# A change to a kernel

A Trainium2 kernel in Tile. Each change is traced through the code before it is run; then its result is given, and at the end why.

## The kernel

This version passes the check below. Lines that stand in the diff are not repeated here, as marked.

~~~python
from contextlib import ExitStack
import concourse.bass as bass
import concourse.tile as tile
from concourse import mybir
from concourse.masks import make_identity
from concourse._compat import with_exitstack
F32 = mybir.dt.float32
AF = mybir.ActivationFunctionType
ALU = mybir.AluOpType
AX = mybir.AxisListType
PSUM = bass.MemoryType.PSUM
# ... lines 12 to 17 stand in the diff
    tc: tile.TileContext,
    x: bass.AP,
    Wq: bass.AP,
    Wk: bass.AP,
    Wv: bass.AP,
    Wp: bass.AP,
    bp: bass.AP,
    rel_table: bass.AP,
    W_r: bass.AP,
    W_k: bass.AP,
    W_v: bass.AP,
    mu_r: bass.AP,
    mu_k: bass.AP,
    out: bass.AP,
):
    nc = tc.nc
    B, T, C = x.shape
    H, _, D = Wq.shape
    P = 128
# ... lines 37 to 54 stand in the diff
    wvT = const.tile([P, NC, C], F32, name="wvT")
    bp_bc = const.tile([P, C], F32, name="bp_bc")
# ... lines 57 to 102 stand in the diff
        nc.vector.tensor_tensor(
            line[:, :, P : P + MAX_REL],
            tab[:, 1 : MAX_REL + 1, :].rearrange("p k h -> p h k"),
            tab[:, 0:1, :].rearrange("p k h -> p h k").to_broadcast([P, H, MAX_REL]),
# ... lines 107 to 402 stand in the diff
    "L0_attn_Wk",
    "L0_attn_Wv",
    "L0_attn_Wp",
    "L0_attn_bp",
    "L0_attn_rel_table",
    "L0_ffn_W_r",
    "L0_ffn_W_k",
    "L0_ffn_W_v",
    "L0_ffn_mu_r",
    "L0_ffn_mu_k",
]
_OUTS = [((8, 1024, 256), "float32")]
def kernel(**inputs):
    import numpy as _np
    import concourse.bacc as _bacc
    import concourse.tile as _tile
    from concourse import mybir as _mybir
    from concourse.bass_utils import run_bass_kernel_spmd as _run
    nc = _bacc.Bacc("TRN2", target_bir_lowering=False, num_devices=1)
    arrays, args = {}, []
    for name in _INS:
        a = _np.ascontiguousarray(inputs[name])
        arrays[f"in_{name}_dram"] = a
        args.append(nc.dram_tensor(f"in_{name}_dram", a.shape, _mybir.dt.from_np(a.dtype), kind="ExternalInput").ap())
    for i, (shape, dtype) in enumerate(_OUTS):
        dt = _mybir.dt.from_np(_np.dtype(dtype))
        args.append(nc.dram_tensor(f"out_{i}_dram", shape, dt, kind="ExternalOutput").ap())
    with _tile.TileContext(nc) as tc:
        tile_attn_ffn_block(tc, *args)
    r = _run(nc, [arrays], core_ids=[0])
    got = tuple(r.results[0][f"out_{i}_dram"] for i in range(len(_OUTS)))
    return got[0]
~~~

## The check

Each version is built for the chip and then run in the instruction-level simulator with its race detector on. The run must end, and the outputs must be finite and agree with the reference within bounds. A version can fail by a data race, a semaphore race, a deadlock, NaN or inf, wrong values, a read of memory that it has not written, or a refusal by the build. The simulator fills memory that was never written with NaN and refuses most reads of bytes that still belong to an earlier tile. Tile gives a tile its slot at its first write; tiles of one tag take their slots in the order in which the code first writes them, while other ready work may be reordered; a deadlock over slots is found when the kernel is built.

## Change 1, to the kernel above

~~~diff
--- before.py
+++ after.py
@@ -12,6 +12,7 @@
 EPS = 1e-5
 MAX_REL = 16
 MASKED = -1e30
+ORDER = (7, 1, 6, 0, 5, 3, 4, 2)
 @with_exitstack
 def tile_attn_ffn_block(
     ctx: ExitStack,
@@ -37,18 +38,19 @@
     NT = T // P
     NC = C // P
     NPAIR = H // 2
-    QB = 512
-    NQB = T // QB
-    TPB = QB // P
+    NCP = NT // 2
+    CT = 2 * P
+    HB = 512
     BW = P + MAX_REL
     WL = P - 1 + BW
+    QD = 32
+    NQ = P // QD
     QSCALE = D**-0.5
+    assert (NT, NC) == (8, 2)
     const = ctx.enter_context(tc.tile_pool(name="const", bufs=1))
+    ctx.enter_context(tc.manual_schedule())
     ident = const.tile([P, P], F32, name="ident")
     make_identity(nc, ident)
-    wq_sb = const.tile([P, NC, H * D], F32, name="wq_sb")
-    wk_sb = const.tile([P, NC, H * D], F32, name="wk_sb")
-    wv_sb = const.tile([P, NC, H * D], F32, name="wv_sb")
     wp_sb = const.tile([P, NPAIR, C], F32, name="wp_sb")
     wrT = const.tile([P, NC, C], F32, name="wrT")
     wkT = const.tile([P, NC, C], F32, name="wkT")
@@ -57,46 +59,80 @@
     mu = const.tile([P, 2, NC], F32, name="mu")
     onem = const.tile([P, 2, NC], F32, name="onem")
     bm = const.tile([P, H, BW], F32, name="bm")
-    mhalf = const.tile([P, NT], F32, name="mhalf")
+    mhalf = const.tile([P, 2], F32, name="mhalf")
     nc.gpsimd.memset(mhalf, -0.5)
-    big = ctx.enter_context(tc.tile_pool(name="big", bufs=1))
     dram = ctx.enter_context(tc.tile_pool(name="dram", bufs=1, space=bass.MemoryType.DRAM))
-    ps_s = ctx.enter_context(tc.tile_pool(name="ps_s", bufs=2, space=PSUM))
-    ps_t = ctx.enter_context(tc.tile_pool(name="ps_t", bufs=2, space=PSUM))
+    ps_l = ctx.enter_context(tc.tile_pool(name="ps_l", bufs=1, space=PSUM))
+    ps_h = ctx.enter_context(tc.tile_pool(name="ps_h", bufs=1, space=PSUM))
     ps_m = ctx.enter_context(tc.tile_pool(name="ps_m", bufs=2, space=PSUM))
-    n_evac = [0]
-    def evac(dst, src):
-        n_evac[0] += 1
-        if n_evac[0] % 2:
-            nc.vector.tensor_copy(dst, src)
-        else:
-            nc.scalar.copy(dst, src)
-    def load_x(b):
-        xb = big.tile([P, NT, C], F32, tag="xb", name=f"xb_{b}", bufs=2)
-        for g in range(NQB):
-            nc.sync.dma_start(
-                xb[:, g * TPB : (g + 1) * TPB, :],
-                x[b, g * QB : (g + 1) * QB, :].rearrange("(n p) c -> p n c", p=P),
+    small = ctx.enter_context(tc.tile_pool(name="small", bufs=4))
+    ins = ctx.enter_context(tc.tile_pool(name="ins", bufs=2))
+    acts = ctx.enter_context(tc.tile_pool(name="acts", bufs=2))
+    def pm_tile(name):
+        return ps_m.tile([P, HB], F32, tag="pm", name=name)
+    def load_rows(b, c, what):
+        t = ins.tile(
+            [P, 2, C], F32, tag=what, name=f"{what}_{b}_{c}", bufs=2 if what == "xin" else 1
+        )
+        nc.sync.dma_start(
+            t, x[b, c * CT : (c + 1) * CT, :].rearrange("(n p) c -> p n c", p=P)
+        )
+        return t
+    def load_weights(pr):
+        res = []
+        for name, w in (("wq", Wq), ("wk", Wk), ("wv", Wv)):
+            t = ins.tile([P, NC, P], F32, tag=name, name=f"{name}_{pr}")
+            for cc in range(NC):
+                nc.sync.dma_start(
+                    t[:, cc, :].rearrange("p (h d) -> p h d", d=D),
+                    w[2 * pr : 2 * pr + 2, cc * P : (cc + 1) * P, :].rearrange("h p d -> p h d"),
+                )
+            res.append(t)
+        return res
+    def norm_stats(src, what):
+        st = small.tile([P, 2, 6], F32, tag="st", name=f"st_{what}")
+        mv = small.tile([P, 2, 2], F32, tag="mv", name=f"mv_{what}")
+        for i in range(2):
+            nc.vector.bn_stats(st[:, i, :], src[:, i, :])
+            nc.vector.bn_aggr(mv[:, i, :], st[:, i, :])
+        ve = small.tile([P, 2], F32, tag="ve", name=f"ve_{what}")
+        nc.vector.tensor_scalar(ve, mv[:, :, 1], EPS, None, ALU.add)
+        rs = small.tile([P, 2], F32, tag="rs", name=f"rs_{what}")
+        nc.gpsimd.tensor_tensor(rs, ve, mhalf, ALU.pow)
+        nb = small.tile([P, 2], F32, tag="nb", name=f"nb_{what}")
+        nc.vector.scalar_tensor_tensor(nb, mv[:, :, 0], -1.0, rs, ALU.mult, ALU.mult)
+        return rs, nb
+    def normed(dst, src, rn):
+        rs, nb = rn
+        for i in range(2):
+            nc.gpsimd.tensor_scalar(
+                dst[:, i, :], src[:, i, :], rs[:, i : i + 1], nb[:, i : i + 1], ALU.mult, ALU.add
             )
-        return xb
-    xb_first = load_x(0)
-    for dst, src in ((wq_sb, Wq), (wk_sb, Wk), (wv_sb, Wv)):
-        for cc in range(NC):
-            nc.sync.dma_start(
-                dst[:, cc, :].rearrange("p (h d) -> p h d", d=D),
-                src[:, cc * P : (cc + 1) * P, :].rearrange("h p d -> p h d"),
-            )
-    nc.sync.dma_start(wp_sb, Wp.rearrange("(k p) c -> p k c", p=P))
-    nc.scalar.dma_start(bp_bc, bp.partition_broadcast(P))
-    for i, m in enumerate((mu_r, mu_k)):
-        nc.scalar.dma_start(mu[:, i, :], m.rearrange("(k p) -> p k", p=P))
-    nc.vector.tensor_scalar(onem, mu, -1.0, 1.0, ALU.mult, ALU.add)
+    def turned(dst, src, what):
+        pm = pm_tile(f"pm_t_{what}")
+        pmv = pm.rearrange("p (c t) -> p c t", c=NC)
+        for k in range(2):
+            for cc in range(NC):
+                nc.tensor.transpose(
+                    pmv[:, cc, k * P : (k + 1) * P], src[:, k, cc * P : (cc + 1) * P], ident
+                )
+        nc.scalar.copy(dst, pmv)
+    first_rows = [load_rows(0, c, "xin") for c in range(2)]
+    first_w = load_weights(0)
     with tc.tile_pool(name="prep", bufs=1) as prep:
         tab = prep.tile([P, MAX_REL + 1, H], F32, name="tab")
         nc.scalar.dma_start(
             tab.rearrange("p k h -> p (k h)"),
             rel_table[0 : MAX_REL + 1, :].rearrange("k h -> (k h)").partition_broadcast(P),
         )
+        raws = []
+        for src in (W_r, W_k, W_v):
+            raw = prep.tile([P, NC, C], F32, tag="raw", name="raw", bufs=3)
+            nc.scalar.dma_start(raw, src.rearrange("(k p) c -> p k c", p=P))
+            raws.append(raw)
+        nc.scalar.dma_start(bp_bc, bp.partition_broadcast(P))
+        for i, m in enumerate((mu_r, mu_k)):
+            nc.scalar.dma_start(mu[:, i, :], m.rearrange("(k p) -> p k", p=P))
         line = prep.tile([P, H, WL], F32, name="line")
         nc.gpsimd.memset(line[:, :, 0:P], 0.0)
         nc.gpsimd.memset(line[:, :, P + MAX_REL : WL], MASKED)
@@ -107,296 +143,395 @@
             ALU.subtract,
         )
         skew = dram.tile([P, H * WL], F32, name="skew")
-        nc.scalar.dma_start(skew, line.rearrange("p h w -> p (h w)"))
+        nc.sync.dma_start(skew, line.rearrange("p h w -> p (h w)"))
         moved = bass.AP(
             tensor=skew.tensor,
             offset=skew.offset + P - 1,
             ap=[[H * WL - 1, P], [WL, H], [1, BW]],
         )
-        nc.scalar.dma_start(bm, moved)
-        for src, dst in ((W_r, wrT), (W_k, wkT), (W_v, wvT)):
-            raw = prep.tile([P, NC, C], F32, tag="raw", name="raw", bufs=2)
-            nc.scalar.dma_start(raw, src.rearrange("(k p) c -> p k c", p=P))
+        nc.sync.dma_start(bm, moved)
+        nc.vector.tensor_scalar(onem, mu, -1.0, 1.0, ALU.mult, ALU.add)
+        for raw, dst, scale in zip(raws, (wrT, wkT, wvT), (1.0, 1.0, 0.5)):
+            pm = pm_tile("pm_w")
+            pmv = pm.rearrange("p (c t) -> p c t", c=NC)
             for cc in range(NC):
-                pt = ps_t.tile([P, QB], F32, tag="pt", name="pt_w")
                 for dd in range(NC):
                     nc.tensor.transpose(
-                        pt[:, dd * P : (dd + 1) * P], raw[:, dd, cc * P : (cc + 1) * P], ident
+                        pmv[:, cc, dd * P : (dd + 1) * P], raw[:, dd, cc * P : (cc + 1) * P], ident
                     )
-                evac(dst[:, cc, :], pt[:, :C])
-    acts = ctx.enter_context(tc.tile_pool(name="acts", bufs=2))
-    small = ctx.enter_context(tc.tile_pool(name="small", bufs=4))
-    def norm_stats(src, n, what):
-        st = small.tile([P, n, 6], F32, tag=f"st{n}", name=f"st_{what}")
-        mv = small.tile([P, n, 2], F32, tag=f"mv{n}", name=f"mv_{what}")
-        for i in range(n):
-            nc.vector.bn_stats(st[:, i, :], src[:, i, :])
-            nc.vector.bn_aggr(mv[:, i, :], st[:, i, :])
-        ve = small.tile([P, n], F32, tag=f"ve{n}", name=f"ve_{what}")
-        nc.vector.tensor_scalar(ve, mv[:, :, 1], EPS, None, ALU.add)
-        rs = small.tile([P, n], F32, tag=f"rs{n}", name=f"rs_{what}")
-        nc.gpsimd.tensor_tensor(rs, ve, mhalf[:, :n], ALU.pow)
-        return mv, rs
-    def normed(dst, src, mv, rs, i):
-        nc.vector.tensor_scalar(
-            dst, src, mv[:, i, 0:1], rs[:, i : i + 1], ALU.subtract, ALU.mult
-        )
-    def transposed(src, dst, off, i0, mv, rs, what):
-        for i in range(i0, i0 + TPB, 2):
-            pt = ps_t.tile([P, QB], F32, tag="pt", name=f"pt_{what}_{i}")
-            ptv = pt.rearrange("p (c t) -> p c t", c=NC)
-            for k in range(2):
-                xn = acts.tile([P, C], F32, tag="xn", name=f"xn_{what}_{i + k}")
-                normed(xn, src[:, i + k, :], mv, rs, i + k - i0)
+            nc.scalar.mul(dst, pmv, scale)
+    nc.sync.dma_start(wp_sb, Wp.rearrange("(k p) c -> p k c", p=P))
+    turnp = ctx.enter_context(tc.tile_pool(name="turnp", bufs=1))
+    turn_l = turnp.tile([P, NT, NQ, 2, 2, QD], F32, name="turn_l")
+    nc.vector.memset(turn_l[:, NT - 1, :, 0, :, :], 0.0)
+    turn_h = turnp.tile([P, NT // 2, NQ, 2, 2, QD], F32, name="turn_h")
+    nc.vector.memset(turn_h[:, 1, :, 0, :, :], 0.0)
+    nc.vector.memset(turn_h[:, 3, :, 0, :, :], 0.0)
+    def stages_in(b, halves):
+        for c in range(NCP):
+            box = {}
+            def s0(c=c, box=box):
+                box["x"] = first_rows[c] if b == 0 and c < 2 else load_rows(b, c, "xin")
+            def s1(c=c, box=box):
+                box["rn"] = norm_stats(box["x"], f"in_{b}_{c}")
+            def s2(c=c, box=box):
+                xn = acts.tile([P, 2, C], F32, tag="xn", name=f"xn_in_{b}_{c}")
+                normed(xn, box["x"], box["rn"])
+                box["xn"] = xn
+            def s3(c=c, box=box):
+                if c % 2 == 0:
+                    halves.append(
+                        acts.tile([P, NC, HB], F32, tag=f"xnT{c // 2}", name=f"xnT_{b}_{c // 2}")
+                    )
+                o = (c % 2) * CT
+                turned(halves[c // 2][:, :, o : o + CT], box["xn"], f"in_{b}_{c}")
+            yield from (s0, s1, s2, s3)
+    def stages_out(b, c, oT, ys):
+        box = {}
+        def s0():
+            box["x"] = load_rows(b, c, "xre")
+            box["ao"] = acts.tile([P, 2, C], F32, tag="ao", name=f"ao_{b}_{c}")
+        def mm(k):
+            def go():
+                pm = pm_tile(f"pm_p_{b}_{c}_{k}")
+                for pr in range(NPAIR):
+                    nc.tensor.matmul(
+                        pm[:, :C],
+                        oT[pr, c][:, k * P : (k + 1) * P],
+                        wp_sb[:, pr, :],
+                        start=(pr == 0),
+                        stop=(pr == NPAIR - 1),
+                    )
+                nc.vector.tensor_tensor(box["ao"][:, k, :], pm[:, :C], bp_bc, ALU.add)
+            return go
+        def s3():
+            box["rn"] = norm_stats(box["ao"], f"ao_{b}_{c}")
+        def s4():
+            y = acts.tile([P, 2, C], F32, tag=f"y{c}", name=f"y_{b}_{c}", bufs=1)
+            normed(y, box["ao"], box["rn"])
+            nc.gpsimd.tensor_tensor(y, y, box["x"], ALU.add)
+            ys[c] = y
+        return [s0, mm(0), mm(1), s3, s4]
+    def stages_ffn(b, c, ys, carry):
+        box = {}
+        def s0():
+            box["rn"] = norm_stats(ys[c], f"y_{b}_{c}")
+        def s1():
+            box["yn"] = acts.tile([P, 2, C], F32, tag="xn", name=f"yn_{b}_{c}")
+            normed(box["yn"], ys[c], box["rn"])
+        def s2():
+            ynT = acts.tile([P, NC, CT + 1], F32, tag="ynT", name=f"ynT_{b}_{c}", bufs=1)
+            if c == 0:
+                nc.gpsimd.memset(ynT[:, :, 0], 0.0)
+            else:
+                nc.gpsimd.tensor_copy(ynT[:, :, 0], carry[0])
+            turned(ynT[:, :, 1 : CT + 1], box["yn"], f"y_{b}_{c}")
+            if c + 1 < NCP:
+                carry[:] = [small.tile([P, NC], F32, tag="carry", name=f"carry_{b}_{c}")]
+                nc.gpsimd.tensor_copy(carry[0], ynT[:, :, CT])
+            box["ynT"] = ynT
+        def mix(w, name):
+            def go():
+                ynT = box["ynT"]
+                t = acts.tile([P, NC, CT], F32, tag=name, name=f"{name}_{b}_{c}", bufs=1)
                 for cc in range(NC):
-                    nc.tensor.transpose(
-                        ptv[:, cc, k * P : (k + 1) * P], xn[:, cc * P : (cc + 1) * P], ident
-                    )
-            evac(dst[:, :, off + i * P : off + (i + 2) * P], ptv)
-    def norm_in(b, xb):
-        xnT = big.tile([P, NC, T], F32, tag="xnT", name=f"xnT_{b}")
-        for g in range(NQB):
-            mv, rs = norm_stats(xb[:, g * TPB : (g + 1) * TPB, :], TPB, f"in_{b}_{g}")
-            transposed(xb, xnT, 0, g * TPB, mv, rs, f"in_{b}")
-        return xnT
-    def project_qk(b, pr, xnT):
-        res = []
-        for name, w, scale in (("q", wq_sb, QSCALE), ("k", wk_sb, 1.0)):
-            t = acts.tile([P, T], F32, tag=f"{name}T", name=f"{name}T_{b}_{pr}")
-            for g in range(NQB):
-                pm = ps_m.tile([P, QB], F32, tag="pm", name=f"pm_{name}_{b}_{pr}_{g}")
-                for cc in range(NC):
-                    nc.tensor.matmul(
-                        pm,
-                        w[:, cc, pr * P : (pr + 1) * P],
-                        xnT[:, cc, g * QB : (g + 1) * QB],
-                        start=(cc == 0),
-                        stop=(cc == NC - 1),
-                    )
-                if name == "q":
-                    nc.scalar.mul(t[:, g * QB : (g + 1) * QB], pm, scale)
-                else:
-                    nc.vector.tensor_copy(t[:, g * QB : (g + 1) * QB], pm)
-            res.append(t)
-        return res
-    def project_v(b, vg, xnT):
-        v = acts.tile([P, NT, 2 * P], F32, tag="v", name=f"v_{b}_{vg}")
-        for i in range(0, NT, 2):
-            pm = ps_m.tile([P, QB], F32, tag="pm", name=f"pm_v_{b}_{vg}_{i}")
-            pmv = pm.rearrange("p (k f) -> p k f", k=2)
-            for k in range(2):
-                for cc in range(NC):
-                    nc.tensor.matmul(
-                        pmv[:, k, :],
-                        xnT[:, cc, (i + k) * P : (i + k + 1) * P],
-                        wv_sb[:, cc, vg * 2 * P : (vg + 1) * 2 * P],
-                        start=(cc == 0),
-                        stop=(cc == NC - 1),
-                    )
-            evac(v[:, i : i + 2, :], pmv)
-        return v
-    def scores(b, pr, tb, qT, kT):
-        n = (tb + 1) * P
-        ps = [
-            ps_s.tile([P, T], F32, tag="ps", name=f"ps_{b}_{pr}_{tb}_{hh}") for hh in range(2)
-        ]
-        for c0 in range(0, n, QB):
-            c1 = min(n, c0 + QB)
-            for hh in range(2):
-                rows = slice(hh * D, (hh + 1) * D)
-                nc.tensor.matmul(
-                    ps[hh][:, c0:c1],
-                    qT[rows, tb * P : (tb + 1) * P],
-                    kT[rows, c0:c1],
-                    start=True,
-                    stop=True,
-                )
-        return ps
-    def softmax(b, pr, tb, hh, s):
-        n, h = (tb + 1) * P, 2 * pr + hh
-        w = min(n, BW)
-        nc.vector.tensor_tensor(s[:, n - w : n], s[:, n - w : n], bm[:, h, BW - w :], ALU.add)
-        nmax = small.tile([P, 1], F32, tag="nmax", name=f"nmax_{b}_{pr}_{tb}_{hh}")
-        nc.vector.tensor_reduce(nmax, s[:, :n], AX.X, ALU.max, negate=True)
-        p = acts.tile([P, T], F32, tag="p", name=f"p_{b}_{pr}_{tb}_{hh}", bufs=3)
-        tot = small.tile([P, 1], F32, tag="tot", name=f"tot_{b}_{pr}_{tb}_{hh}")
-        nc.scalar.activation(p[:, :n], s[:, :n], AF.Exp, bias=nmax, scale=1.0, accum_out=tot)
-        rcp = small.tile([P, 1], F32, tag="rcp", name=f"rcp_{b}_{pr}_{tb}_{hh}")
-        nc.vector.reciprocal(rcp, tot)
-        nc.gpsimd.tensor_scalar(p[:, :n], p[:, :n], rcp, 1.0, ALU.mult, ALU.mult)
-        return p
-    def turn(b, pr, tb, hh, p, pT):
-        col = (tb % TPB) * P
-        for q in range(tb // TPB + 1):
-            m = min(TPB, tb + 1 - q * TPB)
-            pt = ps_t.tile([P, QB], F32, tag="pt", name=f"pt_{b}_{pr}_{tb}_{hh}_{q}")
-            for j in range(m):
-                s0 = (q * TPB + j) * P
-                nc.tensor.transpose(pt[:, j * P : (j + 1) * P], p[:, s0 : s0 + P], ident)
-            evac(
-                pT[q][:, 0:m, col : col + P],
-                pt[:, : m * P].rearrange("p (j t) -> p j t", t=P),
-            )
-    def attend(b, pr, g, pTs, v, oT):
-        pm = ps_m.tile([P, QB], F32, tag="pm", name=f"pm_o_{b}_{pr}_{g}")
-        last = (g + 1) * TPB - 1
-        for j in range(last + 1):
-            c0 = max(0, j - g * TPB) * P
-            for hh in range(2):
-                rows = slice(hh * D, (hh + 1) * D)
-                f0 = (pr % 2) * P + hh * D
-                nc.tensor.matmul(
-                    pm[rows, c0:QB],
-                    v[:, j, f0 : f0 + D],
-                    pTs[hh][j // TPB][:, j % TPB, c0:QB],
-                    start=(j == 0),
-                    stop=(j == last),
-                )
-        evac(oT[:, g * QB : (g + 1) * QB], pm)
-    def attention(b, xnT):
-        oTs = [
-            big.tile([P, T], F32, tag="oT", name=f"oT_{b}_{pr}", bufs=NPAIR)
-            for pr in range(NPAIR)
-        ]
-        state = {0: (project_v(b, 0, xnT), *project_qk(b, 0, xnT))}
-        pTs = {}
-        def turn_head(pr, tb, hh, p):
-            g = tb // TPB
-            if tb % TPB == 0:
-                pTs[pr, g, hh] = [
-                    acts.tile(
-                        [P, TPB, QB], F32, tag="pT", name=f"pT_{b}_{pr}_{g}_{hh}_{q}", bufs=4
-                    )
-                    for q in range(g + 1)
-                ]
-            turn(b, pr, tb, hh, p, pTs[pr, g, hh])
-        def attend_block(pr, tb):
-            if tb % TPB == TPB - 1:
-                g = tb // TPB
-                both = [pTs.pop((pr, g, hh)) for hh in range(2)]
-                attend(b, pr, g, both, state[pr][0], oTs[pr])
-        before = None
-        for pr in range(NPAIR):
-            for tb in range(NT):
-                if tb == NT // 2 and pr + 1 < NPAIR:
-                    v = state[pr][0] if pr % 2 == 0 else project_v(b, (pr + 1) // 2, xnT)
-                    state[pr + 1] = (v, *project_qk(b, pr + 1, xnT))
-                ss = scores(b, pr, tb, *state[pr][1:])
-                ps = []
-                for hh in range(2):
-                    ps.append(softmax(b, pr, tb, hh, ss[hh]))
-                    if before is not None:
-                        turn_head(*before[:2], hh, before[2][hh])
-                if before is not None:
-                    attend_block(*before[:2])
-                before = (pr, tb, ps)
-        for hh in range(2):
-            turn_head(*before[:2], hh, before[2][hh])
-        attend_block(*before[:2])
-        return oTs
-    def project_out(b, oTs, xb):
-        for g in range(NQB):
-            i0 = g * TPB
-            ao = big.tile([P, TPB, C], F32, tag="ao", name=f"ao_{b}_{g}")
-            for k in range(0, TPB, 2):
-                pm = ps_m.tile([P, QB], F32, tag="pm", name=f"pm_p_{b}_{g}_{k}")
-                pmv = pm.rearrange("p (k c) -> p k c", k=2)
-                for kk in range(2):
-                    t0 = (i0 + k + kk) * P
-                    for pr in range(NPAIR):
-                        nc.tensor.matmul(
-                            pmv[:, kk, :],
-                            oTs[pr][:, t0 : t0 + P],
-                            wp_sb[:, pr, :],
-                            start=(pr == 0),
-                            stop=(pr == NPAIR - 1),
-                        )
-                for kk in range(2):
-                    nc.vector.tensor_tensor(ao[:, k + kk, :], pmv[:, kk, :], bp_bc, ALU.add)
-            mv, rs = norm_stats(ao, TPB, f"ao_{b}_{g}")
-            for k in range(TPB):
-                normed(ao[:, k, :], ao[:, k, :], mv, rs, k)
-            nc.gpsimd.tensor_tensor(
-                xb[:, i0 : i0 + TPB, :], xb[:, i0 : i0 + TPB, :], ao, ALU.add
-            )
-    def ffn(b, y):
-        carry = small.tile([P, NC], F32, tag="carry", name=f"carry_{b}")
-        nc.gpsimd.memset(carry, 0.0)
-        for g in range(NQB):
-            i0, t0 = g * TPB, g * QB
-            mv, rs = norm_stats(y[:, i0 : i0 + TPB, :], TPB, f"y_{b}_{g}")
-            ynT = big.tile([P, NC, QB + 1], F32, tag="ynT", name=f"ynT_{b}_{g}")
-            nc.vector.tensor_copy(ynT[:, :, 0], carry)
-            transposed(y, ynT, 1 - t0, i0, mv, rs, f"y_{b}")
-            if g + 1 < NQB:
-                carry = small.tile([P, NC], F32, tag="carry", name=f"carry_{b}_{g}")
-                nc.vector.tensor_copy(carry, ynT[:, :, QB])
-            mixed = []
-            for w, name in enumerate(("xr", "xk")):
-                t = big.tile([P, NC, QB], F32, tag=name, name=f"{name}_{b}_{g}")
-                for cc in range(NC):
-                    nc.scalar.mul(t[:, cc, :], ynT[:, cc, 0:QB], onem[:, w, cc : cc + 1])
+                    nc.scalar.mul(t[:, cc, :], ynT[:, cc, 0:CT], onem[:, w, cc : cc + 1])
                     nc.vector.scalar_tensor_tensor(
                         t[:, cc, :],
-                        ynT[:, cc, 1 : QB + 1],
+                        ynT[:, cc, 1 : CT + 1],
                         mu[:, w, cc : cc + 1],
                         t[:, cc, :],
                         ALU.mult,
                         ALU.add,
                     )
-                mixed.append(t)
-            xr, xk = mixed
-            ka = big.tile([P, NC, QB], F32, tag="ka", name=f"ka_{b}_{g}")
+                box[name] = t
+            return go
+        def keys():
+            pm = pm_tile(f"pm_k_{b}_{c}")
+            pmv = pm.rearrange("p (k f) -> p k f", k=2)
             for dd in range(NC):
-                pm = ps_m.tile([P, QB], F32, tag="pm", name=f"pm_k_{b}_{g}_{dd}")
                 for cc in range(NC):
                     nc.tensor.matmul(
-                        pm,
+                        pmv[:, dd, :],
                         wkT[:, cc, dd * P : (dd + 1) * P],
-                        xk[:, cc, :],
+                        box["xk"][:, cc, :],
                         start=(cc == 0),
                         stop=(cc == NC - 1),
                     )
-                nc.scalar.activation(ka[:, dd, :], pm, AF.Relu)
-                nc.gpsimd.tensor_tensor(ka[:, dd, :], ka[:, dd, :], ka[:, dd, :], ALU.mult)
-            f = big.tile([P, TPB, C], F32, tag="ao", name=f"f_{b}_{g}")
-            for k in range(0, TPB, 2):
-                pms = []
-                for lhs, w in ((xr, wrT), (ka, wvT)):
-                    pm = ps_m.tile([P, QB], F32, tag="pm", name=f"pm_f_{b}_{g}_{k}")
-                    for kk in range(2):
-                        for cc in range(NC):
-                            nc.tensor.matmul(
-                                pm[:, kk * C : (kk + 1) * C],
-                                lhs[:, cc, (k + kk) * P : (k + kk + 1) * P],
-                                w[:, cc, :],
-                                start=(cc == 0),
-                                stop=(cc == NC - 1),
-                            )
-                    pms.append(pm)
-                r = acts.tile([P, QB], F32, tag="r", name=f"r_{b}_{g}_{k}", bufs=1)
-                nc.scalar.activation(r, pms[0], AF.Tanh, scale=0.5)
-                nc.gpsimd.tensor_scalar(r, r, 0.5, 0.5, ALU.mult, ALU.add)
-                nc.vector.tensor_tensor(
-                    f[:, k : k + 2, :].rearrange("p k c -> p (k c)"), pms[1], r, ALU.mult
+            ka = acts.tile([P, NC, CT], F32, tag="ka", name=f"ka_{b}_{c}", bufs=1)
+            nc.scalar.activation(ka, pmv, AF.Relu)
+            nc.gpsimd.tensor_tensor(ka, ka, ka, ALU.mult)
+            box["ka"] = ka
+        def second(lhs, w, what):
+            pm = pm_tile(f"pm_{what}_{b}_{c}")
+            pmv = pm.rearrange("p (k f) -> p k f", k=2)
+            for kk in range(2):
+                for cc in range(NC):
+                    nc.tensor.matmul(
+                        pmv[:, kk, :],
+                        lhs[:, cc, kk * P : (kk + 1) * P],
+                        w[:, cc, :],
+                        start=(cc == 0),
+                        stop=(cc == NC - 1),
+                    )
+            return pmv
+        def gate():
+            r = acts.tile([P, 2, C], F32, tag="r", name=f"r_{b}_{c}", bufs=1)
+            nc.scalar.activation(r, second(box["xr"], wrT, "r"), AF.Tanh, scale=0.5)
+            box["r"] = r
+        def values():
+            f = acts.tile([P, 2, C], F32, tag="ao", name=f"f_{b}_{c}")
+            nc.vector.scalar_tensor_tensor(
+                f, box["r"], 1.0, second(box["ka"], wvT, "v"), ALU.add, ALU.mult
+            )
+            box["f"] = f
+        def s8():
+            box["rn2"] = norm_stats(box["f"], f"f_{b}_{c}")
+        def s9():
+            f = box["f"]
+            normed(f, f, box["rn2"])
+            nc.gpsimd.tensor_tensor(f, f, ys[c], ALU.add)
+            nc.sync.dma_start(
+                out[b, c * CT : (c + 1) * CT, :].rearrange("(n p) c -> p n c", p=P), f
+            )
+        return [s0, s1, s2, mix(1, "xk"), mix(0, "xr"), keys, gate, values, s8, s9]
+    def project(b, pr, name, w, g, half, dst, scale):
+        pm = pm_tile(f"pm_{name}_{b}_{pr}_{g}")
+        for cc in range(NC):
+            nc.tensor.matmul(
+                pm, w[:, cc, :], half[:, cc, :], start=(cc == 0), stop=(cc == NC - 1)
+            )
+        nc.scalar.mul(dst[:, g * HB : (g + 1) * HB], pm, scale)
+    def project_v(b, pr, w, g, half, v):
+        pm = pm_tile(f"pm_v_{b}_{pr}_{g}")
+        pmv = pm.rearrange("p (k f) -> p k f", f=P)
+        for k in range(NT // 2):
+            for cc in range(NC):
+                nc.tensor.matmul(
+                    pmv[:, k, :],
+                    half[:, cc, k * P : (k + 1) * P],
+                    w[:, cc, :],
+                    start=(cc == 0),
+                    stop=(cc == NC - 1),
                 )
-            mv, rs = norm_stats(f, TPB, f"f_{b}_{g}")
-            for k in range(TPB):
-                normed(f[:, k, :], f[:, k, :], mv, rs, k)
-            nc.gpsimd.tensor_tensor(f, f, y[:, i0 : i0 + TPB, :], ALU.add)
-            nc.sync.dma_start(
-                out[b, t0 : t0 + QB, :].rearrange("(n p) c -> p n c", p=P), f
+        nc.scalar.copy(v[:, g * NT // 2 : (g + 1) * NT // 2, :], pmv)
+    def scores(st, tb):
+        n = (tb + 1) * P
+        pool, size, tag = (ps_l, T, "sl") if n > HB else (ps_h, HB, "sh")
+        s = pool.tile([P, 2, size], F32, tag=tag, name=f"s_{st['what']}_{tb}")
+        for c0 in range(0, n, HB):
+            c1 = min(n, c0 + HB)
+            for hh in range(2):
+                rows = slice(hh * D, (hh + 1) * D)
+                nc.tensor.matmul(
+                    s[:, hh, c0:c1],
+                    st["q"][rows, tb * P : (tb + 1) * P],
+                    st["k"][rows, c0:c1],
+                    start=True,
+                    stop=True,
+                )
+        return s
+    def attend(st, k, o):
+        pm = pm_tile(f"pm_o_{st['what']}_{k}")
+        d = st["d"][k]
+        for jt in range(2 * k + 2):
+            for hh in range(2):
+                rows = slice(hh * D, (hh + 1) * D)
+                if jt <= 2 * k:
+                    dst = pm[rows, :CT].rearrange("p (g j) -> p g j", j=QD)
+                    src = d[:, jt, :, :, hh, :].rearrange("p q t j -> p (q t) j")
+                else:
+                    dst = pm[rows, :CT].rearrange("p (q t j) -> p q t j", t=2, j=QD)[:, :, 1, :]
+                    src = d[:, jt, :, 1, hh, :]
+                nc.tensor.matmul(
+                    dst,
+                    st["v"][:, jt, rows],
+                    src,
+                    start=(jt == 0),
+                    stop=(jt == 2 * k + 1),
+                )
+        nc.scalar.copy(
+            o.rearrange("p (t q j) -> p t q j", t=2, j=QD),
+            pm[:, :CT].rearrange("p (q t j) -> p t q j", t=2, j=QD),
+        )
+    units = [(b, pr) for b in range(B) for pr in range(NPAIR)]
+    NU = len(units)
+    xnT = {b: [] for b in range(B)}
+    oT = {b: {} for b in range(B)}
+    ys = {b: {} for b in range(B)}
+    state = {}
+    weights = {0: first_w}
+    def unit(u):
+        if u not in state:
+            b, pr = units[u]
+            state[u] = {
+                "what": f"{b}_{pr}",
+                "q": acts.tile([P, T], F32, tag="q", name=f"q_{b}_{pr}"),
+                "k": acts.tile([P, T], F32, tag="k", name=f"k_{b}_{pr}"),
+                "v": acts.tile([P, NT, P], F32, tag="v", name=f"v_{b}_{pr}"),
+                "d": {},
+            }
+        return state[u]
+    def do_qk(u, name, g):
+        if u < NU:
+            b, pr = units[u]
+            i, scale = {"q": (0, QSCALE), "k": (1, 1.0)}[name]
+            project(b, pr, name, weights[u][i], g, xnT[b][g], unit(u)[name], scale)
+    def do_v(u, g):
+        b, pr = units[u]
+        project_v(b, pr, weights[u][2], g, xnT[b][g], unit(u)["v"])
+    def do_av(u, k):
+        if u >= 0:
+            b, pr = units[u]
+            o = acts.tile([P, CT], F32, tag=f"oT{k}", name=f"oT_{b}_{pr}_{k}", bufs=NPAIR + 1)
+            attend(state[u], k, o)
+            oT[b][pr, k] = o
+    def soft_a(u, tb, s):
+        n = (tb + 1) * P
+        w = min(n, BW)
+        pr = units[u][1]
+        nc.vector.tensor_tensor(
+            s[:, :, n - w : n], s[:, :, n - w : n], bm[:, 2 * pr : 2 * pr + 2, BW - w :], ALU.add
+        )
+        nmax = small.tile([P, 2], F32, tag="nmax", name=f"nmax_{u}_{tb}")
+        nc.vector.tensor_reduce(nmax, s[:, :, :n], AX.X, ALU.max, negate=True)
+        tot = small.tile([P, 2], F32, tag="tot", name=f"tot_{u}_{tb}")
+        return {"u": u, "tb": tb, "s": s, "nmax": nmax, "tot": tot, "p": []}
+    def soft_exp(z, hh):
+        n = (z["tb"] + 1) * P
+        size, tag = (T, "pl") if n > HB else (HB, "ph")
+        p = acts.tile([P, size], F32, tag=tag, name=f"p_{z['u']}_{z['tb']}_{hh}", bufs=3)
+        nc.scalar.activation(
+            p[:, :n],
+            z["s"][:, hh, :n],
+            AF.Exp,
+            bias=z["nmax"][:, hh : hh + 1],
+            scale=1.0,
+            accum_out=z["tot"][:, hh : hh + 1],
+        )
+        z["p"].append(p)
+    def soft_scale(z):
+        n = (z["tb"] + 1) * P
+        rcp = small.tile([P, 2], F32, tag="rcp", name=f"rcp_{z['u']}_{z['tb']}")
+        nc.vector.reciprocal(rcp, z["tot"])
+        for hh in range(2):
+            p = z["p"][hh]
+            nc.gpsimd.tensor_scalar(
+                p[:, :n], p[:, :n], rcp[:, hh : hh + 1], 1.0, ALU.mult, ALU.mult
             )
-    xb = xb_first
-    xnT = norm_in(0, xb)
-    for b in range(B):
-        nxt = load_x(b + 1) if b + 1 < B else None
-        oTs = attention(b, xnT)
-        if nxt is not None:
-            xnT = norm_in(b + 1, nxt)
-        project_out(b, oTs, xb)
-        ffn(b, xb)
-        xb = nxt
+    def turn(z, hh):
+        tb = z["tb"]
+        n = (tb + 1) * P
+        buf = turn_l if n > HB else turn_h
+        nc.vector.transpose(
+            buf[:, : tb + 1, :, tb % 2, hh, :].rearrange("p a r j -> p (a r) j"),
+            z["p"][hh][:, :n].rearrange("p (a j) -> p a j", j=QD),
+        )
+    def shuffle(u, k):
+        nj = 2 * k + 2
+        big = nj > NT // 2
+        buf = turn_l if big else turn_h
+        d = turnp.tile(
+            [P, NT if big else NT // 2, NQ, 2, 2, QD],
+            F32,
+            tag="dl" if big else "dh",
+            name=f"d_{u}_{k}",
+        )
+        for r in range(NQ):
+            for q in range(NQ):
+                nc.sync.dma_start(
+                    d[r * QD : (r + 1) * QD, :nj, q, :, :, :].rearrange("p a t h j -> p a (t h j)"),
+                    buf[q * QD : (q + 1) * QD, :nj, r, :, :, :].rearrange("p a t h j -> p a (t h j)"),
+                )
+        state[u]["d"][k] = d
+    steps = [(u, tb) for u in range(NU) for tb in ORDER]
+    def run_all(stages):
+        for s in stages:
+            s()
+    run_all(stages_in(0, xnT[0]))
+    for name in "kq":
+        for g in range(2):
+            do_qk(0, name, g)
+    out_q, ffn_q, in_q, carry = [], [], [], []
+    started = [False] * B
+    live = {}
+    live[0] = scores(unit(0), ORDER[0])
+    soft = {}
+    for i in range(len(steps) + 2):
+        u, it = divmod(i, NT)
+        b = min(u, NU - 1) // NPAIR
+        pr = u % NPAIR
+        if i + 1 < len(steps):
+            nu, ntb = steps[i + 1]
+            live[i + 1] = scores(unit(nu), ntb)
+        fill = []
+        if it == 0 and u < NU:
+            fill = [lambda: do_v(u, 0)]
+            if u + 1 < NU:
+                weights[u + 1] = load_weights(units[u + 1][1])
+            if pr == 0 and b + 1 < B:
+                in_q = list(stages_in(b + 1, xnT[b + 1]))
+        elif it == 1 and u < NU:
+            fill = [lambda: do_v(u, 1)]
+        elif it == 2:
+            fill = [lambda: do_av(u - 1, 2)]
+        elif it == 3:
+            fill = [lambda: do_av(u - 1, 1)]
+        elif it == 4:
+            fill = [lambda: do_qk(u + 1, "k", 0), lambda: do_qk(u + 1, "q", 1)]
+        elif it == 5:
+            fill = [lambda: do_qk(u + 1, "k", 1)]
+        elif it == 6:
+            fill = [lambda: do_av(u, 3), lambda: do_qk(u + 1, "q", 0)]
+        elif it == 7:
+            fill = [lambda: do_av(u, 0)]
+        if fill:
+            fill[0]()
+        if i < len(steps):
+            soft[i] = soft_a(*steps[i], live.pop(i))
+            soft_exp(soft[i], 0)
+        for f in fill[1:]:
+            f()
+        if i < len(steps):
+            soft_exp(soft[i], 1)
+        if 0 <= i - 1 < len(steps):
+            soft_scale(soft[i - 1])
+        if i - 2 >= 0:
+            z = soft.pop(i - 2)
+            for hh in range(2):
+                turn(z, hh)
+            if (i - 2) % NT in (2, 3, 6, 7):
+                shuffle(z["u"], z["tb"] // 2)
+        done = None
+        if it in (6, 7) and pr == NPAIR - 1 and u < NU:
+            done = (b, 3 if it == 6 else 0)
+        elif it in (2, 3) and pr == 0 and u > 0 and u < NU:
+            done = (b - 1, 2 if it == 2 else 1)
+        if ffn_q and it != 6:
+            ffn_q.pop(0)()
+        if out_q:
+            out_q.pop(0)()
+            if 0 in ys[turn_of] and not ffn_q and not started[turn_of]:
+                started[turn_of] = True
+                for c in range(NCP):
+                    ffn_q += stages_ffn(turn_of, c, ys[turn_of], carry)
+        if done:
+            turn_of = done[0]
+            out_q += stages_out(*done, oT[done[0]], ys[done[0]])
+        if in_q and it % 2 == 1:
+            in_q.pop(0)()
+        if u < NU and it == 3 and pr == NPAIR - 1:
+            run_all(in_q)
+            in_q = []
+    run_all(out_q)
+    b = B - 1
+    for k in (2, 1):
+        do_av(NU - 1, k)
+    for k in (2, 1):
+        run_all(stages_out(b, k, oT[b], ys[b]))
+    for c in [] if started[b] else range(NCP):
+        run_all(stages_ffn(b, c, ys[b], carry))
+    run_all(ffn_q)
 _INS = [
     "L0_attn_x",
     "L0_attn_Wq",
~~~

### Trace

1. Hunks in order.
 - ORDER is added, and `manual_schedule` is entered. Whole q/k/v weights are dropped for `load_weights` per pair (tags wq/wk/wv, 2 slots). `mhalf` shrinks to 2 columns.
 - PSUM pools become ps_l, ps_h (1 slot each) and ps_m (2).
 - Prep: `raw` gets 3 slots, wvT is scaled by 0.5, the skew DMAs move to sync.
 - turn_l and turn_h get partial memsets.
 - Input, output and FFN work becomes stage lists in 256-row chunks.
 - Scores hold both heads. The transpose of p moves to `nc.vector.transpose` plus 16 DMAs into `dl`/`dh`. Attend reads d. A new pipelined loop drives everything.

2. PSUM size. ps_l is 2*1024*4 = 8 KiB, 4 banks. ps_h is 4 KiB, 2 banks. ps_m is two of 2 KiB. The sum is 8 banks, exactly full. Each score matmul writes at most 512 columns, inside one bank.

3. Score slots. ORDER alternates 7,1,6,0,5,3,4,2: large, small, large, small. Iteration i first writes scores(i+1), whose pool was used by i-1, and both exps of i-1 were written in the previous iteration. The last 2 of a unit is small and the next 7 is large, so the seam holds as well.

4. SBUF. H is not printed; the sum is made for H=16 (NPAIR=8), for which 40 FFN stages at 7 per unit fit in a batch of 8 units.
 - const: 512+8192+6144+1024+64+9216+32 = 25184.
 - small: about 320*4 = 1280.
 - ins: 4096+2048+6144 = 12288.
 - acts: xn 4096, xnT 16384, ao 4096, y 8192, ynT 2080, xk/xr 4096, ka/r 4096, q/k/v 24576, oT 9*4*1024 = 36864, pl 12288, ph 6144, in total 122912.
 - turnp: 16384+8192+16384+8192 = 49152.
 - The total is 210816 against about 208 KiB. It fits with about 2,000 bytes left. prep is closed before turnp opens, and its 17344+6144+1088 bytes lie under those 49152. A smaller H needs less.

5. Transpose layout. The vector transpose works on 32x32 blocks in its own quadrant (the Trainium skill's VectorE page). So buf[q*32+i, a, r, t, hh, j] = p[q*32+j, a*128+r*32+i]. The DMA puts this at d[r*32+i, a, q, t, hh, j]: key on the partition, query q*32+j on the free axis. The merge `(a r)` has strides 512 and 128 with r=4, so it is one step.

6. Are bytes of turn_l or turn_h read unwritten? k=3 copies nj=8 blocks. tb=7 fills t=1 blocks 0..7, tb=6 fills t=0 blocks 0..6, and block 7 of t=0 is the memset. k=2 copies 6: tb=5 fills t=1, tb=4 fills t=0 blocks 0..4, and block 5 of t=0 still holds finite data of tb=6. For jt=2k+1=5, attend takes `d[:, jt, :, 1, hh, :]` only, so that stale block is unused. In turn_h, k=0 reads block 1 and k=1 reads block 3 of t=0, both memset. Closed.

7. Attend for k=3: jt 0..6 write all 256 columns, jt=7 writes only t=1, adding on set bits. The two heads use partitions 0..63 and 64..127, separate quadrants, so each `start` clears its own (the Trainium skill's PSUM page). The evacuation maps q*64+t*32+j to t*128+q*32+j, which is row order for the output matmul.

8. d slots, one each. dl: shuffle k=3 at it 4, read at it 6; shuffle k=2 at the next it 0, read at it 2. dh: k=0 at it 5, read at 7; k=1 at the next it 1, read at 3. No overlap.

9. p slots: can three be enough? In iteration 2, tag pl holds step 0 hh0 and hh1 and step 2 hh0; `soft_exp(soft[i], 1)` asks for a fourth, while `turn(z, hh)` of step 0 stands later in the code. Is that a cycle? The waiting exp is on ScalarE. The turn is on VectorE, behind soft_a(2) and the reciprocal of tot(1). It needs the GpSimd scaling of step 0, issued in iteration 1. None of these needs exp(2,1). In iteration 4, the exp of hh0 takes the slot turned in iteration 2, and the exp of hh1 waits for turn(2, 0), with the same shape. PE fill work between the exps is evacuated on ScalarE ahead of exp(i,1). With per-engine queues no cycle exists. Only a builder that binds slots strictly in program order across engines would stop here.

10. q, k, v and weights. do_qk(u+1) runs at it 4..6, scores of the next 7 at it 7. weights[u+1] loads at it 0, replacing u-1, last read by do_v(u-1,1). v(u) is written at it 0 and 1, v(u-1) is read until it 3, with two slots.

11. oT with 9 slots per k. k=2: the last tile of a batch is written at unit 0 it 2; its matmuls pop at unit 1 its 2 and 3. The next batch's first tile at unit 1 it 2 is the ninth, and the tenth comes in unit 2. k=1: reads end at unit 2 it 0, the tenth write is at unit 2 it 3. Both hold.

12. y and FFN for NPAIR=8. y0 is ready at unit 1 it 0; the FFN runs from unit 1 it 1 to unit 6 it 5. c=1 begins at unit 2 it 4, and y1 came at unit 2 it 2. The next batch's y3 comes after unit 7, so single y slots suffice. xin, xre, ao and xn overlap at most in their slot counts. For the last batch `started[7]` stays False, so the tail emits its FFN once.

13. Arithmetic and operands. (tanh(z/2)+1) times 0.5v equals sigmoid(z)*v. nb = -mean*rs, so x*rs+nb is the norm. GpSimd operands are all SBUF. mu and onem are loaded before use. The skew write and read keep their tile dependency on sync.

14. Weighing. The riskiest new access is the fourth p tile with three slots; it closes because the turn on VectorE depends on nothing after that exp. The SBUF margin is thin but positive. The forecast is a pass, with a slot deadlock at build as the remaining danger.

Verdict before the run: it passes the check (chance of passing: 70 in 100).

### Result

The version passed the check. It also gave the right result on a Trainium2 chip.

## Why change 1 passed

A near version deadlocked:

~~~text
DeadlockException: Deadlock detected!
Tile y_1_3_5980 (needed by I-5981, InstTensorScalarPtr from kernel.py::108) is waiting for a slot of tag 'y3' of pool 'acts' (bufs=1); all of that tag's slots are held by y_0_3_2992.
Tile s_2_0_4_6044 (needed by I-6045, InstMatmult from kernel.py::326) is waiting for a slot of tag 'sl' of pool 'ps_l' (bufs=1); all of that tag's slots are held by s_2_0_5_5950.
If the tiles on a line above must be live at the same time, raise bufs= for their tag or give some of them another tag.
  line 564, in kernel: with _tile.TileContext(nc) as tc:
~~~

From that version to this one:

~~~diff
--- before.py
+++ after.py
@@ -453,5 +453,6 @@
         for g in range(2):
             do_qk(0, name, g)
-    out_q, ffn_q, in_q = [], [], []
+    out_q, ffn_q, in_q, carry = [], [], [], []
+    started = [False] * B
     live = {}
     live[0] = scores(unit(0), ORDER[0])
@@ -507,14 +508,15 @@
         elif it in (2, 3) and pr == 0 and u > 0 and u < NU:
             done = (b - 1, 2 if it == 2 else 1)
+        if ffn_q and it != 6:
+            ffn_q.pop(0)()
         if out_q:
             out_q.pop(0)()
-        elif ffn_q and it not in (6, 7):
-            ffn_q.pop(0)()
+            if 0 in ys[turn_of] and not ffn_q and not started[turn_of]:
+                started[turn_of] = True
+                for c in range(NCP):
+                    ffn_q += stages_ffn(turn_of, c, ys[turn_of], carry)
         if done:
+            turn_of = done[0]
             out_q += stages_out(*done, oT[done[0]], ys[done[0]])
-            if done[1] == 1:
-                carry = []
-                for c in range(NCP):
-                    ffn_q += stages_ffn(done[0], c, ys[done[0]], carry)
         if in_q and it % 2 == 1:
             in_q.pop(0)()
@@ -523,5 +525,4 @@
             in_q = []
     run_all(out_q)
-    run_all(ffn_q)
     b = B - 1
     for k in (2, 1):
@@ -529,7 +530,7 @@
     for k in (2, 1):
         run_all(stages_out(b, k, oT[b], ys[b]))
-    carry = []
-    for c in range(NCP):
+    for c in [] if started[b] else range(NCP):
         run_all(stages_ffn(b, c, ys[b], carry))
+    run_all(ffn_q)
 _INS = [
     "L0_attn_x",
~~~

The tightest place is tag `y3` with `bufs=1`. `y_1_3` is first written on GpSimd by `normed`, and the last reader of `y_0_3` is `nc.gpsimd.tensor_tensor(f, f, ys[c], ALU.add)` in the fortieth FFN stage. If that stage is issued after the new write, the write waits for work behind it in its own queue.

Taking NPAIR=8 (H is not printed), this version queues the FFN as soon as `0 in ys[turn_of]`. Its separate `if ffn_q and it != 6:` pops seven stages a unit alongside `out_q`. All forty are issued by unit 6, it 5; the next batch's y3 comes in the following unit 0, it 3.

The near version queued the FFN only at `done[1] == 1` and popped it under `elif`, outside it 6 and 7. `out_q` drains at unit 2, it 2, so 3 + 5*6 = 33 stages are issued. Seven remain, among them the last read of `y_0_3`. That matches the message: `y_1_3_5980` waits for `y_0_3_2992`. The stall on tag `sl` likely follows: in the same iteration, it 3, `in_q.pop(0)()` runs `norm_stats`, whose `pow` stands behind the blocked GpSimd write. Its `nb` on VectorE waits for that `pow`, and the next iteration's `soft_a`, which the exps that free `s_2_0_5` need, stands behind `nb`.

The slot rule comes from the stated Tile behaviour and the message; that GpSimd's work keeps its written order here comes from `manual_schedule`, not from the chip's queue.

The trace in hindsight. The forecast was right. Step 12 decided it: its FFN span, unit 1 it 1 to unit 6 it 5, recounts correctly, as does the late arrival of y3. Step 14 ranked the p tile as riskiest, while the near version broke on y.

Step 6 is false at "both memset": that holds for block 1 of `turn_h`, t=0, only until tb=2 first writes blocks 0..2. Later units read finite old data there, which attend skips because jt=1 uses t=1 only.

Steps 4, 11 and 12 rest on the guess H=16. Step 9 rests on per-engine queues under `manual_schedule`. The pass settles that the build fits in memory and finds no cycle over the p slots; the result on the chip was also right.

To carry over. When work is spread over queues in a hand-ordered schedule, count the pops between a single-slot tile's first write and the next tile of its tag, and check that the old tile's last reader is issued before the new write whenever both stand on one engine.
